# A change to a kernel

A Trainium2 kernel in raw Bass. Each change is traced through the code before it is run; then its result is given, and at the end why.

## The inputs

From the reference program:

~~~python
kernel_name = 'mk_flamingo_gated_d2_seqx_r4_d79ab9'
~~~

The reference program's inputs, by name, type and shape:

~~~text
x: float32 [16, 256, 256]
ctx_1024: float32 [16, 77, 256]
mask_Bx1xSxS2_if1: int32 [16, 1, 256, 77]
mask_1x1xSxS2_ik0: int32 [1, 1, 256, 77]
g_xattn: float32 [2]
g_ffn: float32 [2]
L0_xattn_Wq: float32 [256, 256]
L0_xattn_Wk: float32 [256, 256]
L0_xattn_Wv: float32 [256, 256]
L0_xattn_Wo: float32 [256, 256]
L0_xattn_bo: float32 [256]
L0_ffn_gate_w: float32 [8, 256]
L0_ffn_gate_up_w: float32 [8, 2048, 256]
L0_ffn_down_w: float32 [8, 256, 1024]
L1_xattn_wq_w: float32 [256, 256]
L1_xattn_wq_b: float32 [256]
L1_xattn_wk_w: float32 [256, 256]
L1_xattn_wk_b: float32 [256]
L1_xattn_wv_w: float32 [256, 256]
L1_xattn_wv_b: float32 [256]
L1_xattn_wo_w: float32 [256, 256]
L1_xattn_wo_b: float32 [256]
L1_ffn_w_freq_real: float32 [256, 256]
L1_ffn_w_freq_imag: float32 [256, 256]
L1_ffn_bias: float32 [256]
~~~

## The kernel

This version passes the check below. Parts that the changes do not touch are left out, as marked.

~~~python
from contextlib import ExitStack
import numpy as np
import concourse.bass as bass
from concourse import mybir
F32 = mybir.dt.float32
F16 = mybir.dt.float16
BF16 = mybir.dt.bfloat16
I32 = mybir.dt.int32
U32 = mybir.dt.uint32
ALU = mybir.AluOpType
ACT = mybir.ActivationFunctionType
AX = mybir.AxisListType.X
P = 128
NB, S, D = 16, 256, 256
S2 = 77
H, DH = 16, 16
KC = D // P
QT = S // P
HC = H // KC
E, F = 8, 1024
FC = F // P
TILES = 2 * NB + E
CAP = NB * S + S
SCALE = 64.0
INV = 1.0 / SCALE
BIG = 2.0 ** 100
EPS = 1e-5
ROOT = 0.25
MROW = 96
MK = MROW + H
# ... lines 31 to 36 stand in the diff
    def __init__(self, layer, i, half, par):
        self.i, self.par = i, par
        self.n = i + NB * layer
        self.half = half + NB // 2 * layer
        self.own = half
        self.layer, self._half = layer, half
    def after(self, k):
        up = (self.par + k) // 2
        return Batch(self.layer, self.i + k, self._half + up, (self.par + k) % 2)
def at(layer, i):
    return Batch(layer, i, i // 2, i % 2)
def steps(eng, layer, step):
# ... lines 49 to 51 left out
    with eng.Fori(0, 5) as j:
# ... lines 53 to 59 left out
class Chain:
    def __init__(self, eng, sem, per, i, wait=None):
        self.eng, self.sem, self.per, self.i, self.k = eng, sem, per, i, 0
        self.wait = wait or type(eng).wait_ge
    def link(self, ins):
# ... lines 65 to 67 left out
        self.wait(self.eng, self.sem, self.i * self.per + self.k)
    def end(self):
        assert self.k == self.per, (self.k, self.per)
def build(nc, a, out):
# ... lines 72 to 75 left out
    x1_d = nc.dram_tensor("x1_scratch", (NB * S, D), F32, kind="Internal").ap()
    xs_d = nc.dram_tensor("expert_in", (E * CAP, D), F32, kind="Internal").ap()
    ys_d = nc.dram_tensor("expert_out", (TILES * S, D), F32, kind="Internal").ap()
    def rows(dram, start):
        return dram[bass.ds(start, S), :].rearrange("(p t) d -> p t d", t=QT)
    def tile_row(e, g, t0):
        return nc.s_assert_within(e * CAP + g * S - t0 * S, 0, E * CAP - S,
                                  skip_runtime_bounds_check_because="an expert has at most NB * S rows")
    with ExitStack() as ctx:
        def sb(name, shape, dt):
            return ctx.enter_context(nc.sbuf_tensor(name, shape, dt))
        def sem(name):
            return ctx.enter_context(nc.semaphore(name))
        bank = [ctx.enter_context(nc.psum_tensor(f"bank{i}", [P, 512], F32)) for i in range(8)]
        b_t, b_proj, b_small = bank[0], bank[1], bank[2]
        b_s, b_top, b_pv = bank[3:5], bank[5], bank[6:8]
# ... lines 92 to 97 left out
        mhead = sb("mhead", [MK, H, S2], BF16)
# ... lines 99 to 103 left out
        we_flat = sb("we", [P, 2, 3 * 2 * 2048], F16)
# ... lines 105 to 109 left out
        wat = sb("wat", [P, NW, 2, KC, D], F16)
        ctxs = sb("ctxs", [P, 2, KC, NB * S2], F16)
# ... lines 112 to 114 left out
        bqz = sb("bqz", [P, 2, D], F16)
        nfT = sb("nfT", [P, S], BF16)
        dft = sb("dft", [P, 3, KC, D], F32)
        mf = sb("mf", [P, 2, KC, D], F16)
        xin = sb("xin", [P, 2, QT, D], F32)
        mraw = sb("mraw", [P, 2, QT, S2], I32)
        xb = sb("xb", [P, 2, QT, D], F32)
        eqf = sb("eqf", [P, QT, S2], F32)
# ... lines 123 to 130 left out
        rstd = sb("rstd", [P, 2, QT], F32)
        rq = sb("rq", [P, QT], F32)
        h = sb("h", [P, QT, D], F32)
        hT = sb("hT", [P, 2, KC, S], F16)
        qT = sb("qT", [P, 2, 2, KC, S], F16)
# ... lines 136 to 144 stand in the diff
        x1 = sb("x1", [P, 2, QT, D], F32)
        x3b = sb("x3b", [P, 2, QT, D], F32)
        h2 = sb("h2", [P, 2, QT, D], F32)
        h2T = sb("h2T", [P, KC, S], F32)
        h2s = sb("h2s", [P, 2, KC, S], F16)
# ... lines 150 to 183 left out
        xT = tiles[:, 1024:1536].bitcast(F16).rearrange("p (i c n) -> p i c n", i=2, c=KC)
        ge = tiles[:, 1536:2048].rearrange("p (b n) -> p b n", b=2)
        a32 = tiles[:, 2048:2560].rearrange("p (b n) -> p b n", b=2)
        act16 = tiles[:, 2560:3584].bitcast(F16).rearrange("p (b i n) -> p b i n", b=4, i=2)
        ctx32 = tiles[:, 0:KC * NB * S2].rearrange("p (c n) -> p c n", c=KC)
# ... lines 189 to 194 left out
        s.pool_setup = sem("pool_setup")
# ... lines 196 to 210 left out
        s.normed_high = sem("normed_high")
        s.normed_low = sem("normed_low")
        s.queries = sem("queries")
        s.queries_high = sem("queries_high")
        s.queries_low = sem("queries_low")
# ... lines 216 to 221 stand in the diff
        s.maxima = sem("maxima")
        s.mask_turned = sem("mask_turned")
# ... lines 224 to 229 stand in the diff
        s.attended_high = sem("attended_high")
        s.attended_low = sem("attended_low")
        s.attention_out = sem("attention_out")
        s.row_update = sem("row_update")
        s.update_stored_even = sem("update_stored_even")
# ... lines 235 to 286 left out
        def wait_apart(eng, which, value):
            eng.wait_ge(which, value)
            if not isinstance(value, int):
                used.append(1)
                n = 2 + len(used) % 128
                if eng is nc.vector:
                    eng.memset(cell[0:1, n:n + 1], 0.0)
                else:
                    eng.tensor_tensor(cell[0:1, n:n + 1], cell[0:1, 1:2], cell[0:1, 1:2], ALU.add)
        s_scat = (s.scattered_even, s.scattered_odd)
        s_gat = (s.gathered_even, s.gathered_odd)
# ... lines 298 to 303 stand in the diff
            def load(b):
                src = (x_d, x1_d)[b.layer]
                sp.dma_start(xin[:, b.par], rows(src, b.i * S)).then_inc(s_xin[b.par], 16)
                msk = rows(m0_d, b.i * S) if b.layer == 0 else rows(m1_d, 0)
                sp.dma_start(mraw[:, b.par], msk).then_inc(s_xin[b.par], 16)
            load(at(0, 0))
            sp.dma_start(cst[:], a["consts"]).then_inc(s.consts_in, 16)
            sp.dma_start(ctx32, a["ctxT"].rearrange("(c p) n -> p c n", p=P)).then_inc(s.context_in, 16)
            for k in range(NW):
                sp.dma_start(wst[:, k].rearrange("p (c n) -> p c n", c=KC),
                             a[f"w{k}"].rearrange("(c p) n -> p c n", p=P)).then_inc(s.attention_weights_in, 16)
            sp.dma_start(gates[:], a["gates"].partition_broadcast(P)).then_inc(s.small_inputs_in, 16)
            for k, name in enumerate(("bo0", "bo1", "fb", "bv")):
                sp.dma_start(bias[:, k], a[name].partition_broadcast(P)).then_inc(s.small_inputs_in, 16)
            sp.dma_start(bkq[:], a["bk"]).then_inc(s.small_inputs_in, 16)
            sp.dma_start(bqrow[0:1, :], a["bq"].rearrange("(o d) -> o d", o=1)).then_inc(s.small_inputs_in, 16)
            sp.dma_start(wg[:], a["gwT"].rearrange("(c p) e -> p c e", p=P)).then_inc(s.small_inputs_in, 16)
            load(at(0, 1))
            for k, name in enumerate(("dcos", "dsin", "dnsin")):
                sp.dma_start(dft[:, k], a[name].rearrange("(c p) n -> p c n", p=P)).then_inc(s.fourier_in, 16)
            for k, name in enumerate(("wfr", "wfi")):
                sp.dma_start(wf[:, k], a[name].rearrange("(c p) n -> p c n", p=P)).then_inc(s.fourier_in, 16)
            def free_and_load(b):
                sp.wait_ge(s.normed, b.n - 1)
                sp.wait_ge(s.residual_base, b.n - 1)
                load(b)
            def step0(b, front, tail, pre, ld):
                if ld:
                    free_and_load(b.after(3))
                if tail:
                    keep(b.after(-1))
            def keep(b):
# ... lines 336 to 342 stand in the diff
                sp.dma_start(dst, zeros[:, 0:1].to_broadcast([P, n, D])).then_inc(s.table_zeroed, 16)
            steps(sp, 0, step0)
            keep(at(0, 15))
            for k in range(2):
                sp.wait_ge(s_x1st[k], 16 * (NB // 2))
            sp.wait_ge(s.tiles_counted, 1)
            for k in range(2):
                sp.wait_ge(s_scat[k], 64 * (NB // 2))
            sp.wait_ge(s.padding_zeroed, 16 * E)
            with sp.Fori(0, E) as e:
                t0 = sp.value_load(tbl[0:1, bass.ds(e, 1)], min_val=0, max_val=TILES)
                t1 = sp.value_load(tbl[0:1, bass.ds(e + 1, 1)], min_val=1, max_val=TILES)
                with sp.Fori(t0, t1) as g:
                    sp.wait_ge(s.tile_turned, g + 1)
                    row = tile_row(e, g, t0)
                    sp.dma_start(xs, rows(xs_d, row)).then_inc(s.tile_in, 16)
            tend = sp.value_load(tbl[0:1, E:E + 1], min_val=1, max_val=TILES)
            sp.wait_ge(s.tile_turned, tend + 1)
            sp.dma_start(xs, rows(xs_d, 0)).then_inc(s.tile_in, 16)
            def step1(b, front, tail, pre, ld):
                if ld:
                    free_and_load(b.after(3))
                if tail:
                    store(b.after(-1))
            def store(b):
                sp.wait_ge(s.final_rows, b.i + 1)
                sp.dma_start(rows(out_d, b.i * S), ob[:, b.par]).then_inc(s_ost[b.par], 16)
            for i in range(3):
                free_and_load(at(1, i))
            steps(sp, 1, step1)
            store(at(1, 15))
            for k in range(2):
                sp.wait_ge(s_ost[k], 16 * (NB // 2))
        @block.gpsimd
        def _(pool):
            def weights(chunk, part, par, waited=None):
# ... lines 379 to 382 left out
                pool.tensor_tensor(we[:, par, part, 1], stage, we[:, par, part, 0],
                                   ALU.subtract).then_inc(s.expert_weights, 1)
            def fetch(expert, part):
# ... lines 386 to 389 left out
                dst = wes[:, 0] if part < 2 else wes[:, 0].rearrange("p (c n) -> p c n", c=FC)
                pool.dma_start(dst, src).then_inc(s.expert_weights_in, 16)
# ... lines 392 to 396 left out
            def base(b):
                pool.wait_ge(s_xin[b.par], 32 * (b.half + 1))
                if b.layer == 1:
                    pool.wait_ge(s.experts_added, b.i + 1)
                if not (isinstance(b.n, int) and b.n < 2):
                    pool.wait_ge(s.row_update, b.n - 1)
# ... lines 403 to 408 stand in the diff
                wait_apart(pool, s.keys_out, b.n + 1)
                if not (isinstance(b.n, int) and b.n < 1):
                    wait_apart(pool, s.keys_diagonal, 2 * b.n)
                pool.tensor_copy(kp[:, 0], kf[:]).then_inc(s.keys_split, 1)
                pool.wait_ge(s.keys_split, 2 * b.n + 1)
                pool.tensor_tensor(kp[:, 1], kf[:], kp[:, 0], ALU.subtract).then_inc(s.keys_split, 1)
                pool.wait_ge(s.keys_split, 2 * b.n + 2)
                if not (isinstance(b.n, int) and b.n < 2):
                    pool.wait_ge(s.scores, GP * (b.n - 1))
                for k in range(2):
                    for c in range(KC):
                        ins = pool.tensor_tensor(
                            kbd[:, b.par, k, c],
                            kp[:, k, c].unsqueeze(1).to_broadcast([P, HC, S2]),
                            cst[:, C_SEL:C_SEL + HC].unsqueeze(2).to_broadcast([P, HC, S2]), ALU.mult)
# ... lines 424 to 440 left out
            def residual3(b):
                pool.wait_ge(s.row_update, b.n + 1)
                if not (isinstance(b.i, int) and b.i < 2):
                    pool.wait_ge(s.final_rows, b.i - 1)
                pool.tensor_tensor(x3b[:, b.par], x1[:, b.par],
                                   bias[:, 2].unsqueeze(1).to_broadcast([P, QT, D]),
                                   ALU.add).then_inc(s.final_base, 1)
            def step(b, front, tail, pre, ld):
# ... lines 449 to 456 stand in the diff
                    residual3(pv)
                if tail and b.layer == 0:
                    scatter(pv)
                if ld and b.layer == 1:
                    gather(b.after(3))
                if pre:
                    kdiag(b.after(2))
                if b.layer == 0 and isinstance(b.i, int) and b.i in (13, 14):
# ... lines 465 to 467 left out
                    pool.wait_ge(s.expert_weights_in, 16 * (part + 1))
                    weights(part, part, 0)
            pool.memset(cell[0:1, 1:2], 0.0).then_inc(s.pool_setup, 1)
            pool.memset(mhalf[:], -0.5).then_inc(s.pool_setup, 1)
            pool.memset(zeros[:], 0.0).then_inc(s.pool_setup, 1)
# ... lines 473 to 480 stand in the diff
            kdiag(at(0, 0))
            base(at(0, 0))
            kdiag(at(0, 1))
            root(at(0, 1))
            fetch(0, 0)
            pool.wait_ge(s.expert_weights_in, 16)
            weights(0, 0, 0)
# ... lines 488 to 491 left out
            with pool.Fori(0, E) as e:
                end = pool.value_load(tbl[0:1, bass.ds(e + (E + 1), 1)], min_val=0, max_val=E * CAP - S)
                pool.dma_start(rows(xs_d, end), zeros[:]).then_inc(s.padding_zeroed, 16)
            def expert(e, par, first=False):
                for part in range(3):
# ... lines 497 to 503 left out
                    weights(chunk, part, par)
# ... lines 505 to 522 left out
        def _(act):
            def h_hi(b):
                act.wait_ge(s.normed_turned, b.n + 1)
                act.activation(hT[:, 0], b_t[:].rearrange("p (c n) -> p c n", c=KC),
                               ACT.Copy).then_inc(s.normed_high, 1)
            def q_hi(b):
                act.wait_ge(s.queries, b.n + 1)
                if not (isinstance(b.n, int) and b.n < 2):
                    act.wait_ge(s.scores, GP * (b.n - 1))
                act.activation(qT[:, b.par, 0], b_proj[:].rearrange("p (c n) -> p c n", c=KC),
                               ACT.Copy, scale=INV).then_inc(s.queries_high, 1)
            def k_out(b):
                act.wait_ge(s.keys_values, b.n + 1)
                if not (isinstance(b.n, int) and b.n < 1):
                    act.wait_ge(s.keys_split, 2 * b.n)
                for c in range(KC):
                    ins = act.activation(kf[:, c], b_small[:, c * S2:(c + 1) * S2], ACT.Identity,
                                         bias=bkq[:, c:c + 1] if b.layer else 0.0, scale=INV)
                ins.then_inc(s.keys_out, 1)
            def m_out(b):
                act.wait_ge(s.mask_turned, b.n + 1)
# ... lines 544 to 553 stand in the diff
                dst = h2T[:] if b.layer == 0 else h2s[:, 0]
                act.activation(dst, src, ACT.Copy).then_inc(s.normed_after_high, 1)
            def a_hi(b):
                act.wait_ge(s.attended_turned, b.n + 1)
                act.activation(aT[:, 0], b_t[:].rearrange("p (c n) -> p c n", c=KC),
                               ACT.Copy).then_inc(s.attended_high, 1)
            def step(b, front, tail, pre, ld):
                nx, pv = b.after(1), b.after(-1)
# ... lines 562 to 564 left out
                if front:
                    h_hi(nx)
                expo(b, 3)
                if front:
                    q_hi(nx)
# ... lines 570 to 572 left out
                expo(b, 5)
                expo(b, 6)
                expo(b, 7)
                if pre:
                    k_out(b.after(2))
# ... lines 578 to 583 stand in the diff
                if k == 0:
                    act.wait_ge(s.attention_weights_in, 16 * NW)
                act.activation(wat[:, k, 0].rearrange("p c n -> p (c n)"), wst[:, k], ACT.Copy,
                               scale=SCALE).then_inc(s.act_setup, 1)
            act.wait_ge(s.context_in, 16)
            act.activation(ctxs[:, 0], ctx32, ACT.Copy).then_inc(s.act_setup, 1)
            act.wait_ge(s.pool_setup, 6)
            act.activation(bqz[0:1, 0], bqrow[0:1, :], ACT.Copy, scale=SCALE).then_inc(s.act_setup, 1)
            for k in range(2):
                act.wait_ge(s.fourier_product, k + 1)
                act.activation(afT[:, k], b_f[k][:].rearrange("p (c n) -> p c n", c=KC),
                               ACT.Copy).then_inc(s.fourier_read, 1)
            act.wait_ge(s.fourier_product, 3)
            act.activation(mf[:, 0], b_f[2][:].rearrange("p (c n) -> p c n", c=KC), ACT.Copy,
# ... lines 598 to 605 stand in the diff
            act.wait_ge(s.gap_exponential, 1)
            act.activation(wexp[:], gap[:], ACT.Exp).then_inc(s.gap_exponential, 1)
            act.wait_ge(s.tiles_counted, 1)
            def x_hi(g):
                act.wait_ge(s.tile_turned, g + 2)
                act.activation(xT[:, 0], b_t[:].rearrange("p (c n) -> p c n", c=KC),
                               ACT.Copy).then_inc(s.tile_high, 1)
# ... lines 613 to 615 left out
            with act.Fori(0, E) as e:
                t0 = act.value_load(tbl[0:1, bass.ds(e, 1)], min_val=0, max_val=TILES)
                t1 = act.value_load(tbl[0:1, bass.ds(e + 1, 1)], min_val=1, max_val=TILES)
                with act.Fori(t0, t1) as g:
                    for fc in range(FC):
                        act.wait_ge(s.gate_up, g * FC + (fc + 1))
                        act.wait_ge(s.product, g * FC + (fc + 7))
                        act.activation(ge[:, fc % 2], bank[1 + fc % 3][:, 0:S], ACT.Gelu,
                                       scale=INV).then_inc(s.gelu, 1)
# ... lines 625 to 627 left out
                    for t in range(QT):
                        act.activation(ysb[:, t], bank[4 + t][:, 0:D], ACT.Copy,
                                       scale=INV).then_inc(s.expert_rows, 1)
                    act.wait_ge(s.expert_rows, g * 2 + 4)
                    act.dma_start(rows(ys_d, g * S), ysb).then_inc(s.expert_rows_stored, 16)
            h_hi(at(1, 0))
# ... lines 634 to 641 stand in the diff
        @block.vector
        def _(dve):
            def stats(kind, src, sem_done, b, par):
                ch = Chain(dve, (s.stats_step, s.stats_after_step)[kind], 1, b.n, wait_apart)
                dve.bn_stats(st[:, kind, 0], src[:, par, 0])
# ... lines 647 to 667 left out
            def mask_rows(b, first=False):
# ... lines 669 to 675 left out
                dve.tensor_tensor(bm[:, :, 0:S2], eqf[:],
                                  nbig[:].unsqueeze(2).to_broadcast([P, QT, S2]), ALU.mult)
            def pre_norm(b, first=False):
# ... lines 679 to 685 left out
                for t in range(QT):
                    ins = dve.tensor_scalar(h[:, t], xin[:, b.par, t], mv[:, 0, t, 0:1], rq[:, t:t + 1],
                                            ALU.subtract, ALU.mult)
                ins.then_inc(s.normed, 1)
            def low(dst, hi, src, done, hi_done, n, scale):
                dve.wait_ge(hi_done, n + 1)
                dve.scalar_tensor_tensor(dst, src[:].rearrange("p (c n) -> p c n", c=KC), scale, hi,
# ... lines 693 to 701 stand in the diff
                else:
# ... lines 703 to 708 stand in the diff
                dve.tensor_reduce(bm[:, t, MROW + 4 * q:MROW + 4 * q + 4],
                                  b_top[:, 0:4 * S2].rearrange("p (h k) -> p h k", h=4),
                                  AX, ALU.max).then_inc(s.maxima, 1)
            def normalise(b):
                dve.wait_ge(s.weighted_values, GP * (b.n + 1))
                if not (isinstance(b.n, int) and b.n < 1):
                    dve.wait_ge(s.attended_turned, b.n)
                ch = Chain(dve, s.attended_step, 1, b.n)
                o = [b_pv[t][:, 0:H * (DH + 1)].rearrange("p (h d) -> p h d", h=H) for t in range(QT)]
                dve.reciprocal(rden[:, 0], o[0][:, :, DH])
                ch.link(dve.reciprocal(rden[:, 1], o[1][:, :, DH]))
                for t in range(QT):
                    ins = dve.tensor_tensor(att[:, t].rearrange("p (h d) -> p h d", h=H), o[t][:, :, 0:DH],
                                            rden[:, t].unsqueeze(2).to_broadcast([P, H, DH]), ALU.mult)
                ins.then_inc(s.attended, 1)
            def residual(b):
                dve.wait_ge(s.attention_out, b.n + 1)
                dve.wait_ge(s.residual_base, b.n + 1)
                if b.layer == 0:
                    if not (isinstance(b.i, int) and b.i < 2):
                        dve.wait_ge(s_x1st[b.par], b.own * 16)
                elif not (isinstance(b.i, int) and b.i < 2):
# ... lines 731 to 736 left out
            def renorm(b):
                dve.wait_ge(s.root_after, b.n + 1)
                if b.layer == 0:
                    if not (isinstance(b.i, int) and b.i < 2):
                        dve.wait_ge(s_scat[b.par], b.own * 64)
                else:
                    if not (isinstance(b.n, int) and b.i < 2):
                        dve.wait_ge(s.normed_after_turned, b.n - 1)
                for t in range(QT):
                    ins = dve.tensor_scalar(h2[:, b.par, t], x1[:, b.par, t], mv[:, 1, t, 0:1],
                                            rstd[:, 1, t:t + 1], ALU.subtract, ALU.mult)
                ins.then_inc(s.normed_after, 1)
            def route(b):
# ... lines 750 to 756 left out
                dve.tensor_tensor(gap[:, bass.ds(b.i, 1)].rearrange("p o t -> p (o t)"),
                                  top[:, :, 1], top[:, :, 0], ALU.subtract)
# ... lines 759 to 766 left out
            def place(b):
# ... lines 768 to 776 left out
                if not (isinstance(b.i, int) and b.i < 2):
# ... lines 778 to 782 left out
            def recall(b):
                if not (isinstance(b.i, int) and b.i < 2):
# ... lines 785 to 787 left out
            def finish(b):
                dve.wait_ge(s.fourier_out, b.i + 1)
                dve.wait_ge(s.final_base, b.i + 1)
                if not (isinstance(b.i, int) and b.i < 2):
# ... lines 792 to 796 left out
            def q_low(b):
                low(qT[:, b.par, 1], qT[:, b.par, 0], b_proj, s.queries_low, s.queries_high, b.n, INV)
            def h2_low(b):
                low(h2s[:, 1], h2s[:, 0], b_t, s.normed_after_low, s.normed_after_high, b.n, 1.0)
            def step(b, front, tail, pre, ld):
# ... lines 802 to 843 stand in the diff
            dve.tensor_copy(utb[:], cst[:, C_UT:C_UT + P])
            dve.tensor_copy(oneb[:], cst[:, C_ONE:C_ONE + P])
            dve.tensor_copy(carry[:], cst[:, C_BASE:C_BASE + E])
            dve.tensor_copy(mhead[:], cst[0:MK, C_MH:C_END].rearrange("p (h k) -> p h k", h=H)).then_inc(s.consts_in, 1)
            dve.wait_ge(s.act_setup, 1)
# ... lines 849 to 851 left out
            for k in range(NW):
                dve.wait_ge(s.act_setup, k + 2)
                dve.scalar_tensor_tensor(wat[:, k, 1].rearrange("p c n -> p (c n)"), wst[:, k], SCALE,
                                         wat[:, k, 0].rearrange("p c n -> p (c n)"),
                                         ALU.mult, ALU.subtract).then_inc(s.dve_setup, 1)
            dve.wait_ge(s.act_setup, NW + 2)
            dve.tensor_tensor(ctxs[:, 1], ctx32, ctxs[:, 0], ALU.subtract).then_inc(s.dve_setup, 1)
            dve.wait_ge(s.act_setup, NW + 3)
            dve.scalar_tensor_tensor(bqz[0:1, 1], bqrow[0:1, :], SCALE, bqz[0:1, 0],
                                     ALU.mult, ALU.subtract).then_inc(s.dve_setup, 1)
# ... lines 862 to 875 stand in the diff
            steps(dve, 0, step)
            residual(at(0, 15))
            renorm(at(0, 15))
            route(at(0, 15))
            place(at(0, 15))
            ch = Chain(dve, s.count_step, 13 + 2 * E, 0)
            ch.link(dve.tensor_tensor(ntf[:], carry[:], cst[:, C_BASE:C_BASE + E], ALU.subtract))
            ch.link(dve.tensor_scalar(nti[:], ntf[:], float(S - 1), None, ALU.add))
# ... lines 884 to 891 left out
            ch.link(dve.tensor_scalar(shift[:], ntf[:], float(S), -float(CAP), ALU.mult, ALU.add))
# ... lines 893 to 912 left out
            def x_low(g):
                dve.wait_ge(s.tile_high, g + 1)
                dve.tensor_tensor(xT[:, 1], b_t[:].rearrange("p (c n) -> p c n", c=KC), xT[:, 0],
                                  ALU.subtract).then_inc(s.tile_low, 1)
            dve.wait_ge(s.tiles_counted, 1)
            x_low(0)
            with dve.Fori(0, E) as e:
                t0 = dve.value_load(tbl[0:1, bass.ds(e, 1)], min_val=0, max_val=TILES)
                t1 = dve.value_load(tbl[0:1, bass.ds(e + 1, 1)], min_val=1, max_val=TILES)
                with dve.Fori(t0, t1) as g:
                    for fc in range(FC):
                        dve.wait_ge(s.gelu, g * FC + (fc + 1))
                        dve.scalar_tensor_tensor(a32[:, fc % 2], bank[1 + fc % 3][:, S:2 * S], INV,
# ... lines 926 to 930 left out
                        dve.tensor_tensor(act16[:, fc % 4, 1], a32[:, fc % 2], act16[:, fc % 4, 0],
                                          ALU.subtract).then_inc(s.activation, 1)
                    x_low(g + 1)
            for i in range(3):
                recall(at(1, i))
                if i == 0:
                    dve.wait_ge(s.token_weights, 1)
                if i == 1:
                    pre_stats(at(1, 0))
                    mask_rows(at(1, 0))
                    dve.tensor_copy(nfb[:], nf[:]).then_inc(s.unmasked_ready, 1)
# ... lines 942 to 949 stand in the diff
            pre_norm(at(1, 1))
            steps(dve, 1, step)
            residual(at(1, 15))
            renorm(at(1, 15))
            h2_low(at(1, 15))
            finish(at(1, 15))
        @block.tensor
        def _(pe):
            def turn(dst, src):
                for c in range(KC):
                    for t in range(QT):
                        last = pe.transpose(dst[:, c * S + t * P:c * S + (t + 1) * P],
                                            src[:, t, c * P:(c + 1) * P], ident)
                return last
            def t_h(b):
                pe.wait_ge(s.normed, b.n + 1)
                turn(b_t, h).then_inc(s.normed_turned, 1)
# ... lines 967 to 969 left out
            def proj_q(b):
                pe.wait_ge(s.normed_low, b.n + 1)
                for m in range(KC):
                    n = 0
                    total = 6 + (2 if b.layer else 0)
                    if b.layer:
                        for k in range(2):
                            pe.matmul(b_proj[:, m * S:(m + 1) * S], bqz[:, k, m * P:(m + 1) * P], nfT[:],
                                      start=n == 0, stop=False)
                            n += 1
                    for c in range(KC):
                        for i, j in PASSES:
                            n += 1
                            last = pe.matmul(b_proj[:, m * S:(m + 1) * S],
                                             wat[:, 4 * b.layer, i, c, m * P:(m + 1) * P], hT[:, j, c],
                                             start=n == 1, stop=n == total)
                last.then_inc(s.queries, 1)
            def proj_kv(b):
                for m in range(KC):
                    for n, (c, i, j) in enumerate([(c, i, j) for c in range(KC) for i, j in PASSES]):
                        pe.matmul(b_small[:, m * S2:(m + 1) * S2],
                                  wat[:, 4 * b.layer + 1, i, c, m * P:(m + 1) * P],
                                  ctxs[:, j, c, bass.ds(b.i * S2, S2)], start=n == 0, stop=n == 5)
                for n, (c, i, j) in enumerate([(c, i, j) for c in range(KC) for i, j in PASSES]):
                    last = pe.matmul(b_small[0:S2, 160:416], ctxs[:, i, c, bass.ds(b.i * S2, S2)],
                                     wat[:, 4 * b.layer + 2, j, c], start=n == 0, stop=n == 5)
                last.then_inc(s.keys_values, 1)
            def top_scores(b, g):
                t, q = g // 4, g % 4
                dst = b_top[:, 0:4 * S2]
                if g == 0:
                    pe.wait_ge(s.queries_high, b.n + 1)
                    pe.wait_ge(s.keys_diagonal, 2 * b.n + 2)
                    if not (isinstance(b.n, int) and b.n < 1):
                        pe.wait_ge(s.mask_ready, b.n)
                else:
                    pe.wait_ge(s.maxima, b.n * GP + g)
                pe.matmul(dst, qT[:, b.par, 0, q // 2, t * P:(t + 1) * P],
                          kbd[:, b.par, 0, q // 2, 4 * (q % 2):4 * (q % 2) + 4], start=True, stop=False)
                pe.matmul(dst, identb[:], bm[:, t, 0:S2].unsqueeze(1).to_broadcast([P, 4, S2]),
                          start=False, stop=True).then_inc(s.top_scores, 1)
            def t_mask(b):
                pe.wait_ge(s.maxima, GP * (b.n + 1))
                for t in range(QT):
                    last = pe.transpose(b_top[0:MK, 384 + 64 * t:384 + 64 * (t + 1)].bitcast(BF16),
                                        bm[:, t], identb[:])
                last.then_inc(s.mask_turned, 1)
            def scores(b, g):
                if g == 0:
                    pe.wait_ge(s.mask_ready, b.n + 1)
                    pe.wait_ge(s.queries_low, b.n + 1)
                if g >= 2:
                    pe.wait_ge(s.weights, b.n * GP + (g - 1))
                for j in range(2):
                    head = 2 * g + j
                    c, hh = head // HC, head % HC
                    dst = b_s[g % 2][0:S2, j * S:(j + 1) * S]
                    for n, (ki, qi) in enumerate(PASSES):
                        pe.matmul(dst, kbd[:, b.par, ki, c, hh], qT[:, b.par, qi, c], start=n == 0, stop=False)
                    last = pe.matmul(dst, mhead[:, head], mrhs[:], start=False, stop=True)
# ... lines 1030 to 1045 stand in the diff
                turn(b_t, att).then_inc(s.attended_turned, 1)
            def token_major(lhs, weight, done):
                for t in range(QT):
                    for n, (c, i, j) in enumerate([(c, i, j) for c in range(KC) for i, j in PASSES]):
                        last = pe.matmul(b_proj[:, t * D:(t + 1) * D], lhs[:, i, c, t * P:(t + 1) * P],
                                         weight[:, j, c], start=n == 0, stop=n == 5)
                last.then_inc(done, 1)
# ... lines 1053 to 1055 left out
            def logits(b):
                for t in range(QT):
                    for c in range(KC):
                        last = pe.matmul(b_small[:, t * E:(t + 1) * E], h2T[:, c, t * P:(t + 1) * P],
                                         wg[:, c], start=c == 0, stop=c == KC - 1)
                last.then_inc(s.logits, 1)
# ... lines 1062 to 1068 left out
            def step(b, front, tail, pre, ld):
                nx, pv = b.after(1), b.after(-1)
                scores(b, 0)
                scores(b, 1)
                if tail:
# ... lines 1074 to 1090 stand in the diff
                        pe.wait_ge(s.normed_low, nx.n + 1)
# ... lines 1092 to 1104 stand in the diff
                        if front:
                            pe.wait_ge(s.values_out, nx.n + 1)
                        logits(pv)
                    else:
                        pe.wait_ge(s.normed_after_low, pv.i + 1)
                        if front:
                            pe.wait_ge(s.queries_low, nx.n + 1)
                        token_major(h2s, mf, s.fourier_out)
# ... lines 1113 to 1119 stand in the diff
                if front:
# ... lines 1121 to 1132 stand in the diff
                    else:
                        pe.wait_ge(s.values_out, nx.n + 1)
                    proj_kv(b.after(2))
                if front:
                    t_mask(nx)
# ... lines 1138 to 1140 left out
                else:
                    pe.wait_ge(s.normed_low, nx.n + 1)
                t_att(b)
            pe.wait_ge(s.fourier_in, 16 * 5)
            for k, terms in enumerate((((0, 0), (1, 1)), ((1, 0), (0, 2)))):
                for m in range(KC):
                    for n, (c, w, f) in enumerate([(c, w, f) for c in range(KC) for w, f in terms]):
                        last = pe.matmul(b_f[k][:, m * D:(m + 1) * D], wf[:, w, c, m * P:(m + 1) * P],
                                         dft[:, f, c], start=n == 0, stop=n == 3)
                last.then_inc(s.fourier_product, 1)
            pe.wait_ge(s.fourier_read, 2)
            for m in range(KC):
                for n, (c, w) in enumerate([(c, w) for c in range(KC) for w in range(2)]):
                    last = pe.matmul(b_f[2][:, m * D:(m + 1) * D], afT[:, w, c, m * P:(m + 1) * P],
                                     dft[:, (0, 2)[w], c], start=n == 0, stop=n == 3)
            last.then_inc(s.fourier_product, 1)
# ... lines 1157 to 1159 left out
            t_h(b0)
            proj_kv(b0)
            proj_q(b0)
            pe.wait_ge(s.values_out, 1)
            proj_kv(at(0, 1))
            for g in range(GP):
                top_scores(b0, g)
# ... lines 1167 to 1180 left out
            def up(par, g, fc):
                pe.wait_ge(s.product, g * FC + ((fc + 6) if fc >= 3 else (7, 8, 6)[fc]))
                for half in range(2):
                    col = half * F + fc * P
                    for n, (c, i, j) in enumerate([(c, i, j) for c in range(KC) for i, j in PASSES]):
                        last = pe.matmul(bank[1 + fc % 3][:, half * S:(half + 1) * S],
                                         gate_up[:, par, c, i, col:col + P], xT[:, j, c],
                                         start=n == 0, stop=n == 5)
                last.then_inc(s.gate_up, 1)
            def down(par, g, fc):
# ... lines 1191 to 1193 left out
                for t in range(QT):
                    for n, (i, j) in enumerate(PASSES):
                        last = pe.matmul(bank[4 + t][:, 0:D], act16[:, fc % 4, i, t * P:(t + 1) * P],
                                         we[:, par, 2, j, fc * D:(fc + 1) * D],
                                         start=fc == 0 and n == 0, stop=fc == FC - 1 and n == 2)
                last.then_inc(s.down, 1)
# ... lines 1200 to 1217 left out
            t_h(b1)
            pe.wait_ge(s.unmasked_ready, 1)
            for t in range(QT):
                last = pe.transpose(b_top[0:1, 384 + 64 * t:384 + 64 * (t + 1)].bitcast(BF16),
                                    nfb[:, t:t + 1], identb[:])
            last.then_inc(s.unmasked_turned, 1)
# ... lines 1224 to 1226 left out
            pe.wait_ge(s.values_out, NB + 1)
            proj_kv(at(1, 1))
            for g in range(GP):
                top_scores(b1, g)
# ... lines 1231 to 1238 left out
def tables():
# ... lines 1240 to 1244 left out
    c[:, C_SEL:C_SEL + HC] = r[:, None] // DH == np.arange(HC)[None, :]
    c[:, C_IOTA:C_IOTA + E] = np.arange(E)
    c[:, C_BASE:C_BASE + E] = np.arange(E) * CAP
    m = np.zeros((P, H, S2), np.float32)
    for k in range(S2):
        m[k, :, k] = 1.0
    for head in range(H):
        m[MROW + head, head, :] = -1.0
    c[:, C_MH:C_END] = m.reshape(P, -1)
    angle = 2.0 * np.pi * (np.outer(np.arange(D), np.arange(D)) % D) / D
    return c, np.cos(angle).astype(np.float32), np.sin(angle).astype(np.float32)
def kernel(**inputs):
# ... lines 1257 to 1260 left out
    laid = {
        "x": arr["x"], "mask0": arr["mask_Bx1xSxS2_if1"], "mask1": arr["mask_1x1xSxS2_ik0"],
        "consts": consts, "dcos": dcos, "dsin": dsin, "dnsin": tables()[2] * np.float32(-1),
        "ctxT": arr["ctx_1024"].transpose(2, 0, 1).reshape(D, NB * S2),
# ... lines 1265 to 1283 left out
    out = nc.dram_tensor("out_0", (NB, S, D), F32, kind="ExternalOutput").ap()
# ... lines 1285 to 1287 left out
~~~

## The check

Each version is built for the chip and then run in the instruction-level simulator with its race detector on. The run must end, and the outputs must be finite and agree with the reference within bounds. A version can fail by a data race, a semaphore race, a deadlock, NaN or inf, wrong values, a read of memory that it has not written, or a refusal by the build. The simulator fills memory that was never written with NaN and refuses most reads of bytes that still belong to an earlier tile.

## Change 1, to the kernel above

~~~diff
--- before.py
+++ after.py
@@ -31,6 +31,7 @@
 GP = 2 * H // 4
 NW = 8
 PASSES = ((0, 0), (0, 1), (1, 0))
+POOL_LOW = (1, 4)
 C_ID, C_UT, C_ONE, C_SEL, C_IOTA, C_BASE, C_MH = 0, 128, 256, 384, 392, 400, 408
 C_END = C_MH + H * S2
 class Batch:
@@ -136,9 +137,11 @@
         kf = sb("kf", [P, KC, S2], F32)
         kp = sb("kp", [P, 2, KC, S2], F16)
         kbd = sb("kbd", [P, 2, 2, KC, HC, S2], F16)
-        vaug = sb("vaug", [P, 2, H, DH + 1], F32)
+        v32 = sb("v32", [P, H, DH], F32)
+        vaug = sb("vaug", [P, 2, 2, H, DH + 1], F16)
         mrhs = sb("mrhs", [MK, S], BF16)
-        pr = sb("pr", [P, 4, 2 * S], F32)
+        pr32 = sb("pr32", [P, 2, 2 * S], F32)
+        pr = sb("pr", [P, 4, 2, 2 * S], F16)
         rden = sb("rden", [P, QT, H], F32)
         att = sb("att", [P, QT, D], F32)
         aT = sb("aT", [P, 2, KC, S], F16)
@@ -216,6 +219,8 @@
         s.keys_values = sem("keys_values")
         s.keys_out = sem("keys_out")
         s.values_out = sem("values_out")
+        s.values_high = sem("values_high")
+        s.values_low = sem("values_low")
         s.keys_split = sem("keys_split")
         s.keys_diagonal = sem("keys_diagonal")
         s.top_scores = sem("top_scores")
@@ -224,6 +229,8 @@
         s.mask_ready = sem("mask_ready")
         s.scores = sem("scores")
         s.weights = sem("weights")
+        s.weights_low = sem("weights_low")
+        s.weights_low_pool = sem("weights_low_pool")
         s.weighted_values = sem("weighted_values")
         s.attended = sem("attended")
         s.attended_turned = sem("attended_turned")
@@ -298,6 +305,17 @@
         s_xin = (s.rows_in_even, s.rows_in_odd)
         s_x1st = (s.update_stored_even, s.update_stored_odd)
         s_ost = (s.final_stored_even, s.final_stored_odd)
+        def low_done(b, g):
+            mine = [k for k in range(GP) if (k in POOL_LOW) == (g in POOL_LOW)]
+            return (s.weights_low_pool if g in POOL_LOW else s.weights_low,
+                    b.n * len(mine) + (mine.index(g) + 1))
+        def weights_low(eng, b, g):
+            if eng is nc.gpsimd:
+                wait_apart(eng, s.weights, b.n * GP + g + 1)
+            else:
+                eng.wait_ge(s.weights, b.n * GP + g + 1)
+            eng.tensor_tensor(pr[0:S2, g % 4, 1], pr32[0:S2, g % 2], pr[0:S2, g % 4, 0],
+                              ALU.subtract).then_inc(low_done(b, g)[0], 1)
         block = ctx.enter_context(nc.Block())
         @block.sync
         def _(sp):
@@ -336,7 +354,7 @@
                 sp.wait_ge(s.row_update, b.n + 1)
                 sp.dma_start(rows(x1_d, b.i * S), x1[:, b.par]).then_inc(s_x1st[b.par], 16)
             free_and_load(at(0, 2))
-            sp.wait_ge(s.pool_setup, 7)
+            sp.wait_ge(s.pool_setup, 8)
             for k in range(5):
                 n = TILES * S // P // 5
                 dst = ys_d.rearrange("(k p t) d -> k p t d", k=5, p=P)[k]
@@ -403,6 +421,9 @@
                 pool.tensor_tensor(xb[:, b.par], xin[:, b.par],
                                    bias[:, b.layer].unsqueeze(1).to_broadcast([P, QT, D]),
                                    ALU.add).then_inc(s.residual_base, 1)
+            def w_low(b, g):
+                if g in POOL_LOW:
+                    weights_low(pool, b, g)
             def root(b):
                 ln_root(0, s.root, s.variance, b)
             def kdiag(b):
@@ -449,8 +470,10 @@
                 pv = b.after(-1)
                 if front:
                     base(b.after(1))
+                w_low(b, 1)
                 if tail:
                     ln_root(1, s.root_after, s.variance_after, pv)
+                w_low(b, 4)
                 if pre:
                     root(b.after(2))
                 if tail and b.layer == 1:
@@ -473,8 +496,9 @@
             pool.memset(bm[:], 0.0).then_inc(s.pool_setup, 1)
             pool.memset(nfT[:], 0.0).then_inc(s.pool_setup, 1)
             pool.memset(bqz[:], 0.0).then_inc(s.pool_setup, 1)
-            pool.memset(vaug[:], 1.0).then_inc(s.pool_setup, 1)
-            pool.wait_ge(s.pool_setup, 7)
+            pool.memset(vaug[:, :, 0], 1.0).then_inc(s.pool_setup, 1)
+            pool.memset(vaug[:, :, 1], 0.0).then_inc(s.pool_setup, 1)
+            pool.wait_ge(s.pool_setup, 8)
             pool.wait_ge(s.consts_in, 16)
             pool.wait_ge(s.dve_setup, 3)
             root(at(0, 0))
@@ -544,10 +568,18 @@
                 act.activation(mrhs[:], b_top[0:MK, 384:512].bitcast(BF16), ACT.Copy).then_inc(s.mask_ready, 1)
             def expo(b, g):
                 act.wait_ge(s.scores, b.n * GP + g + 1)
+                if not (isinstance(b.n, int) and b.n * GP + g < 2):
+                    act.wait_ge(*(low_done(b, g - 2) if g >= 2 else low_done(b.after(-1), g - 2 + GP)))
                 if not (isinstance(b.n, int) and b.n * GP + g < 4):
                     act.wait_ge(s.weighted_values, b.n * GP + (g - 3))
-                act.activation(pr[0:S2, g % 4], b_s[g % 2][0:S2, :], ACT.Exp,
+                act.activation(pr32[0:S2, g % 2], b_s[g % 2][0:S2, :], ACT.Exp, scale=ROOT)
+                act.activation(pr[0:S2, g % 4, 0], b_s[g % 2][0:S2, :], ACT.Exp,
                                scale=ROOT).then_inc(s.weights, 1)
+            def v_hi(b):
+                act.wait_ge(s.values_out, b.n + 1)
+                if not (isinstance(b.n, int) and b.n < 2):
+                    act.wait_ge(s.weighted_values, GP * (b.n - 1))
+                act.activation(vaug[0:S2, b.par, 0, :, 0:DH], v32[0:S2], ACT.Copy).then_inc(s.values_high, 1)
             def tail_out(b):
                 act.wait_ge(s.normed_after_turned, b.n + 1)
                 src = b_t[:].rearrange("p (c n) -> p c n", c=KC)
@@ -578,6 +610,8 @@
                 if front:
                     m_out(nx)
                 a_hi(b)
+                if pre:
+                    v_hi(b.after(2))
             act.wait_ge(s.small_inputs_in, 16 * 8)
             act.activation(tg[:], gates[:], ACT.Tanh).then_inc(s.act_setup, 1)
             for k in range(NW):
@@ -598,8 +632,10 @@
                            scale=SCALE / D).then_inc(s.fourier_read, 1)
             h_hi(at(0, 0))
             k_out(at(0, 0))
+            v_hi(at(0, 0))
             q_hi(at(0, 0))
             k_out(at(0, 1))
+            v_hi(at(0, 1))
             m_out(at(0, 0))
             steps(act, 0, step)
             tail_out(at(0, 15))
@@ -634,8 +670,10 @@
             act.wait_ge(s.unmasked_turned, 1)
             act.activation(nfT[0:1, :], b_top[0:1, 384:512].bitcast(BF16), ACT.Copy).then_inc(s.unmasked_ready, 1)
             k_out(at(1, 0))
+            v_hi(at(1, 0))
             q_hi(at(1, 0))
             k_out(at(1, 1))
+            v_hi(at(1, 1))
             m_out(at(1, 0))
             steps(act, 1, step)
             tail_out(at(1, 15))
@@ -693,9 +731,9 @@
                                          ALU.mult, ALU.subtract).then_inc(done, 1)
             def v_out(b):
                 dve.wait_ge(s.keys_out, b.n + 1)
-                if not (isinstance(b.n, int) and b.n < 2):
-                    dve.wait_ge(s.weighted_values, GP * (b.n - 1))
-                dst = vaug[0:S2, b.par, :, 0:DH]
+                if not (isinstance(b.n, int) and b.n < 1):
+                    dve.wait_ge(s.values_high, b.n)
+                dst = v32[0:S2]
                 src = b_small[0:S2, 160:416].rearrange("p (h d) -> p h d", h=H)
                 if b.layer == 0:
                     dve.tensor_scalar(dst, src, INV, None, ALU.mult).then_inc(s.values_out, 1)
@@ -703,6 +741,13 @@
                     dve.scalar_tensor_tensor(dst, src, INV,
                                              bias[0:S2, 3].rearrange("p (h d) -> p h d", h=H),
                                              ALU.mult, ALU.add).then_inc(s.values_out, 1)
+            def v_low(b):
+                dve.wait_ge(s.values_high, b.n + 1)
+                dve.tensor_tensor(vaug[0:S2, b.par, 1, :, 0:DH], v32[0:S2], vaug[0:S2, b.par, 0, :, 0:DH],
+                                  ALU.subtract).then_inc(s.values_low, 1)
+            def w_low(b, g):
+                if g not in POOL_LOW:
+                    weights_low(dve, b, g)
             def maxima(b, g):
                 dve.wait_ge(s.top_scores, b.n * GP + g + 1)
                 t, q = g // 4, g % 4
@@ -802,42 +847,53 @@
                 nx, pv = b.after(1), b.after(-1)
                 if ld and b.layer == 1:
                     recall(b.after(3))
+                w_low(b, 0)
                 if tail:
                     residual(pv)
+                w_low(b, 1)
                 if front:
                     front_low(nx)
+                w_low(b, 2)
                 if tail:
                     renorm(pv)
+                w_low(b, 3)
                 if front:
                     q_low(nx)
                 if pre:
                     pre_stats(b.after(2))
                 if front:
                     maxima(nx, 0)
+                w_low(b, 4)
                 if tail and b.layer == 1:
                     h2_low(pv)
                 if front:
                     maxima(nx, 1)
                     maxima(nx, 2)
+                w_low(b, 5)
                 if tail:
                     if b.layer == 0:
                         route(pv)
                     else:
                         finish(pv)
                 if front:
-                    for g in range(3, 6):
-                        maxima(nx, g)
+                    maxima(nx, 3)
+                w_low(b, 6)
+                if front:
+                    maxima(nx, 4)
+                w_low(b, 7)
+                if front:
+                    maxima(nx, 5)
                 if tail and b.layer == 0:
                     place(pv)
                 if front:
                     maxima(nx, 6)
+                    maxima(nx, 7)
                 normalise(b)
-                if front:
-                    maxima(nx, 7)
                 if pre:
                     v_out(b.after(2))
                 low(aT[:, 1], aT[:, 0], b_t, s.attended_low, s.attended_high, b.n, 1.0)
                 if pre:
+                    v_low(b.after(2))
                     pre_norm(b.after(2))
             dve.wait_ge(s.consts_in, 16)
             dve.tensor_copy(identb[:], ident)
@@ -862,14 +918,16 @@
             dve.wait_ge(s.fourier_read, 3)
             dve.scalar_tensor_tensor(mf[:, 1], b_f[2][:].rearrange("p (c n) -> p c n", c=KC), SCALE / D,
                                      mf[:, 0], ALU.mult, ALU.subtract).then_inc(s.dve_setup, 1)
-            dve.wait_ge(s.pool_setup, 7)
+            dve.wait_ge(s.pool_setup, 8)
             pre_stats(at(0, 0))
             pre_norm(at(0, 0), True)
             front_low(at(0, 0))
             pre_stats(at(0, 1))
             v_out(at(0, 0))
+            v_low(at(0, 0))
             q_low(at(0, 0))
             v_out(at(0, 1))
+            v_low(at(0, 1))
             for g in range(GP):
                 maxima(at(0, 0), g)
             pre_norm(at(0, 1))
@@ -942,8 +1000,10 @@
                     pre_norm(at(1, 0))
             front_low(at(1, 0))
             v_out(at(1, 0))
+            v_low(at(1, 0))
             q_low(at(1, 0))
             v_out(at(1, 1))
+            v_low(at(1, 1))
             pre_stats(at(1, 1))
             for g in range(GP):
                 maxima(at(1, 0), g)
@@ -1030,16 +1090,17 @@
                 last.then_inc(s.scores, 1)
             def values(b, g):
                 if g == 0:
-                    pe.wait_ge(s.values_out, b.n + 1)
+                    pe.wait_ge(s.values_low, b.n + 1)
                     if not (isinstance(b.n, int) and b.n < 1):
                         pe.wait_ge(s.attended, b.n)
-                pe.wait_ge(s.weights, b.n * GP + (g + 1))
+                pe.wait_ge(*low_done(b, g))
                 for j in range(2):
                     head = 2 * g + j
                     for t in range(QT):
-                        last = pe.matmul(b_pv[t][:, head * (DH + 1):(head + 1) * (DH + 1)],
-                                         pr[0:S2, g % 4, j * S + t * P:j * S + (t + 1) * P],
-                                         vaug[0:S2, b.par, head], start=True, stop=True)
+                        for n, (vi, pi) in enumerate(PASSES):
+                            last = pe.matmul(b_pv[t][:, head * (DH + 1):(head + 1) * (DH + 1)],
+                                             pr[0:S2, g % 4, pi, j * S + t * P:j * S + (t + 1) * P],
+                                             vaug[0:S2, b.par, vi, head], start=n == 0, stop=n == 2)
                 last.then_inc(s.weighted_values, 1)
             def t_att(b):
                 pe.wait_ge(s.attended, b.n + 1)
@@ -1074,17 +1135,16 @@
                     if b.layer == 1 and not (isinstance(pv.i, int) and pv.i < 1):
                         pe.wait_ge(s.final_rows, pv.i)
                     proj_o(pv)
+                scores(b, 2)
+                if front:
+                    t_h(nx)
                 values(b, 0)
-                scores(b, 2)
-                if front:
-                    t_h(nx)
-                values(b, 1)
                 scores(b, 3)
                 if front:
                     if tail:
                         pe.wait_ge(s.row_update, pv.n + 1)
                     proj_q(nx)
-                values(b, 2)
+                values(b, 1)
                 scores(b, 4)
                 if tail:
                     if front:
@@ -1092,13 +1152,13 @@
                     t_h2(pv)
                 if front:
                     top_scores(nx, 0)
-                values(b, 3)
+                values(b, 2)
                 if front:
                     top_scores(nx, 1)
                 scores(b, 5)
                 if front:
                     top_scores(nx, 2)
-                values(b, 4)
+                values(b, 3)
                 if tail:
                     pe.wait_ge(s.normed_after_high, pv.n + 1)
                     if b.layer == 0:
@@ -1113,7 +1173,7 @@
                 if front:
                     top_scores(nx, 3)
                 scores(b, 6)
-                values(b, 5)
+                values(b, 4)
                 if front:
                     top_scores(nx, 4)
                 scores(b, 7)
@@ -1121,12 +1181,13 @@
                     top_scores(nx, 5)
                 if tail and b.layer == 0:
                     prefix(pv)
+                values(b, 5)
+                if front:
+                    top_scores(nx, 6)
                 values(b, 6)
                 if front:
-                    top_scores(nx, 6)
+                    top_scores(nx, 7)
                 values(b, 7)
-                if front:
-                    top_scores(nx, 7)
                 if pre:
                     if tail and b.layer == 0:
                         pe.wait_ge(s.placed, pv.i + 1)
~~~

### Trace

1. The diff, in order.
 - `POOL_LOW = (1, 4)`.
 - `v32` (F32), `vaug` split into high/low F16, `pr32` (2 slots), `pr` F16 with 4 slots × high/low.
 - Four semaphores: values_high, values_low, weights_low, weights_low_pool.
 - Helpers `low_done`, `weights_low`.
 - pool_setup waits 7→8, second vaug memset.
 - Pool `w_low(b,1)` and `w_low(b,4)`.
 - ACT: `expo` writes pr32 and pr high, new `v_hi`, new calls.
 - Vector: `v_out` to v32, `v_low`, `w_low`, reordered step.
 - PE: `values` waits on low_done and makes three passes; values run one place later, top_scores 7 before values 7.

2. Setup counts. The memsets that increment pool_setup are cell, mhalf, zeros, bm, nfT, bqz, vaug high, vaug low, so 8. SP, Pool and Vector wait for 8. ACT's wait for 6 still covers bqz. Could `v_hi(at(0,0))` write before the vaug memset? It waits for values_out 1, and Vector's `v_out` comes after `dve.wait_ge(s.pool_setup, 8)`. Closed. The augmented column is 1.0 high and 0.0 low.

3. `low_done`. Pool set [1,4]: targets 2n+1, 2n+2. Vector set [0,2,3,5,6,7]: targets 6n+1 to 6n+6. For n=0, g=5 gives 4; for n=16, g=0 gives 97. Each batch makes exactly 6 and 2 increments, one engine per semaphore. Vector's `w_low(b,1)` and `w_low(b,4)` are empty by the `not in` test. Layer 1: at(1,0).after(-1) has n = -1+16 = 15, so g=0 waits for 15*6+5 = 95 (g=6) and g=1 for 96 (g=7).

4. pr32 slots. `expo(b,g)` writes slot g%2; the previous user is g-2, whose reader is waited for by low_done. n=0, g=0,1 skip it properly. The first activation has no increment; the second, on the same strict FIFO queue, carries it, and engine-attached increments fire on completion. `k_out` has the same shape, increment on the last of two.

5. pr slots. High slot g%4 is rewritten after weighted_values n*8+g-3, so values(g-4) has finished; values(g-4) itself waited for low(g-4), which had read the high part. Low slot: low(g) waits for weights n*8+g+1, which follows ACT's wait on values(g-4). Ordered. values(g) waits for low(g), which follows both activations. Pool and Vector touch only SBUF in `weights_low`; both inputs start in partition 0.

6. Score banks. scores(g) for g≥2 waits for weights(g-2), so both activations have read the bank. For g=0 and 1, the previous values(6) and values(7) waited on low 6 and 7, hence on weights. No PSUM bank conflict.

7. v path. `v_out(b)` rewrites v32 after values_high b.n; Vector's earlier `v_low` read is ahead on the same in-order queue. `v_hi` waits for values_out b.n+1 and weighted_values 8(n-1), so for n=2 batch 0's values are done before parity 0 is overwritten. `v_low` waits for values_high n+1, inheriting that and completion of v32. PE waits for values_low n+1. Bank 2's reader remains `v_out`, still signalling values_out.

8. Prologue deadlock? ACT: h_hi0, k_out0, v_hi0, q_hi0, k_out1, v_hi1, m_out0. Vector: front_low0, v_out0, v_low0, q_low0, v_out1, v_low1, maxima. PE: proj_kv0, proj_q0, wait values_out 1, proj_kv1, top scores. k_out1 needs keys_split 2 from Pool's kdiag0, which needs only keys_out 1. Each dependency points forward; layer 1 has the same order, as far as printed.

9. Middle step b, first half. PE: s0, s1, proj_o, s2, t_h(nx), v0, s3, proj_q(nx), v1, s4, t_h2, top0, v2, top1, s5, top2, v3. exp0 and exp1 need the previous batch's low 6 and 7, done. exp2 needs low0, which Vector makes before residual. h_hi(nx) follows t_h; front_low then lets proj_q run. Pool's base(nx) needs row_update b.n, given by residual(pv) after low0; then low1, freeing exp3 and v1. low2 needs exp2; renorm needs Pool's ln_root, which follows low1. low3 needs exp3, which needs s3 and low1. q_low follows q_hi. maxima0 answers top0, issued before v2. No cycle. The placement of exp 0, 1, 2 and 4 and tail_out falls in omitted lines; exp4 needs s4, low2, v0, all available at either place.

10. Second half. PE: logits or token_major, top3, s6, v4, top4, s7, top5, prefix, v5, top6, v6, top7, v7. exp5 needs s5, low3, v1. Vector's low5 precedes route/finish and maxima3; s5 is issued before top2, so low5 is not blocked by top3. low6 comes after maxima3: exp6 needs s6, Pool low4, v2; s6 follows top3, which needs only maxima2. low7 comes after maxima4: exp7 needs s7, low5, v3; s7 follows top4, which needs maxima3. Top5 needs maxima4, top6 maxima5 (after low7), top7 maxima6 (after place and prefix). maxima7 then precedes normalise, and top7 precedes v7. Closed.

11. Pool against Vector. low4 sits after ln_root(pv), which needs residual(pv); residual3(pv), needed by finish(pv), comes after low4 and root(b+2). low4 needs exp4, which needs s4, low2 and v0; root needs pre_stats, before finish. scatter waits for place after low4, and place needs nothing of Pool beyond the earlier scatter count that renorm(pv) already waited for. kdiag(b+2) needs scores 8(b+1), already past. For layer 1 `recall` was already ahead of residual while gather was behind ln_root, so it could not depend on that same gather. Last trip, b=15 without front: lows 0 to 7 follow each other and values drain in order.

12. End of step. PE proj_kv(b+2), t_mask, t_att; ACT k_out, m_out, a_hi, v_hi; Vector normalise, v_out, low aT, v_low. v_out needs keys_out from k_out; low aT needs a_hi; v_low needs v_hi after a_hi. Consistent.

13. Values. Products: vaug high·pr high, vaug high·pr low, vaug low·pr high; the omitted low·low is about 2^-22. The denominator gets high+low. Exp has the row maximum subtracted, so F16 overflow is not expected. Accumulation: n is innermost, and each group closes before another starts in that bank; `start` clears bits, not data. Both operands are F16.

14. Space. vaug stays at 2176 bytes. pr goes 8192→8192, pr32 adds 4096, v32 adds 1024: +5120 bytes per partition. The base total lies in omitted allocations and aliases, so it cannot be formed. `wait_apart` gains columns from the shared 128-column rotation; its total use is unseen too.

15. Forecast. No printed line gives a race, cycle or wrong count. The riskiest access is expo's rewrite of pr32, closed by `act.wait_ge(*(low_done(b, g - 2) ...))`; the interleaving of lows 6 and 7 with maxima closes by steps 9 and 10. Remaining risk is unseen space and omitted lines.

Verdict before the run: it passes the check (chance of passing: 80 in 100).

### Result

The version failed with a data race.

~~~text
RaceCondition: Single-core race (core 0)
WRITE(v32) without proper synchronization with prior op READ(v32) which is DVE instruction #39, but this WRITE is only synchronized with DVE instructions through #38.
Prior Instruction I-2830 : DVE TensorTensor wait:S[values_high]>=1 out=[dt.float16@vaug_set+272:[[1088, 77], [17, 16], [1, 16]]] in=[dt.float32@v32_set:[[256, 77], [1, 256]], dt.float16@vaug_set:[[1088, 77], [17, 16], [1, 16]]] op=AluOpType.subtract  update:S[values_low]++1
Current Instruction I-2835 : DVE TensorScalarPtr wait:S[values_high]>=1 out=[dt.float32@v32_set:[[256, 77], [1, 256]]] in=[dt.float32@bank2_set+160:[[512, 77], [1, 256]], 0.015625] op0=AluOpType.mult reverse0=False op1=AluOpType.bypass reverse1=False apply_transpose=False is_tensor_scalar_addr=False is_scalar_tensor_tensor=False is_tensor_tensor_scan=False negate_second_output=False  update:S[values_out]++1
~~~

## Trying a fix

The message names DVE's TensorTensor I-2830 as the prior reader of `v32`: this is `v_low(at(0, 0))`, DVE instruction #39. The writer I-2835, `v_out(at(0, 1))`, waits for `values_high` >= 1. ACT raises that count in `v_hi(at(0, 0))`, before `v_low` can start, so the count proves ACT's read and DVE's work through #38, not #39. Step 7 accepted DVE queue order in place of a completion wait; the faulty line is `dve.wait_ge(s.values_high, b.n)`. A repair has to order the rewrite after both readers. `values_low` at `b.n` does: `v_low` raises it on completion, after its own wait for `values_high`. The printed rewrites of `pr32`, `pr` and `vaug` wait for their readers through `low_done` or `weighted_values`.

~~~diff
--- before.py
+++ after.py
@@ -733,5 +733,5 @@
                 dve.wait_ge(s.keys_out, b.n + 1)
                 if not (isinstance(b.n, int) and b.n < 1):
-                    dve.wait_ge(s.values_high, b.n)
+                    dve.wait_ge(s.values_low, b.n)
                 dst = v32[0:S2]
                 src = b_small[0:S2, 160:416].rearrange("p (h d) -> p h d", h=H)
~~~

Before batch n, exactly n calls of `v_low` have raised `values_low`, in both prologues and across the layer change, and each stands earlier in DVE's queue, so the wait adds no cycle. It covers ACT's read through `v_low`'s own wait. No space or instruction is added. The run stopped in the first prologue, so a race or deadlock in the steady steps, or wrong values, may still be hidden; the printed orders show none. Chance of passing: 77 in 100.

The patched version passed the check.

The run confirms the cause: with the wait on `values_low` the race is gone, and no second fault shows; the patched version was not run on a chip. The patch cures the fault with a real order after both readers. It gives up only DVE's freedom to start `v_out` before the previous `v_low` has completed. A second `v32` slot, with a wait for `values_low` at `b.n - 1`, would be another order; it was not run. That exactly n calls of `v_low` come before batch n in the steady steps rests on the flags that `steps` passes, and lines 49 to 51 and 53 to 59 of it are left out.

## Why change 1 failed

The deciding rule comes from the check's message: queue order on DVE does not count as completion of an earlier read. Before the change `v_out` wrote `vaug`, read by PE's `values`, and `s.weighted_values` covered that.

Harm on a chip is unclear. The Trainium skill's VectorE page measures stale same-engine reads after writes, which one intervening op removes; here `q_low` intervenes and the write follows a read.

The trace in hindsight. Step 7 went wrong. It closed the `v32` rewrite with "Vector's earlier `v_low` read is ahead on the same in-order queue", taking issue order for completion order. Step 15 repeated the error: its "No printed line gives a race" is false, and it named the `pr32` rewrite as the riskiest access instead of the `v32` rewrite.

The pair could be seen in print. The prologue runs `v_low(at(0, 0))`, `q_low(at(0, 0))`, `v_out(at(0, 1))`, and substituting b.n = 0 in the first and b.n = 1 in the last gives the same `values_high` target, 1. In the failing version the semaphore that marks the end of `v_low` is waited for only in PE's `values`.

The code also orders work within one engine by semaphore: `kdiag` waits for `s.keys_split` after its own `tensor_copy`, and `Chain` links Vector instructions this way.

The slot targets of steps 3 to 5 and the 5120 bytes of step 14 recount correctly.

To carry over. When a change adds a compute reader of a buffer that is rewritten, even on the engine that rewrites it, check that the rewrite waits for a count that can be reached only after this reader has completed, or, where both are on one engine, that an explicit drain stands between them. The reader's own increment gives such a count, and so does one ordered after it; the count that released the reader does not.
